# A change to a kernel

A Trainium2 kernel in raw Bass. Each change is traced through the code before it is run; then its result is given, and at the end why.

## The inputs

From the reference program:

~~~python
kernel_name = 'mk_xattn_ffn_d4_seqx_r8_6072d8'
~~~

The reference program's inputs, by name, type and shape:

~~~text
x: float32 [4, 512, 128]
ctx_1024: float32 [4, 32, 128]
mask_B_ik0: int32 [4]
mask_Bx1xSxS2_bk1: bool [4, 1, 512, 32]
L0_xattn_Wq: float32 [128, 512]
L0_xattn_Wk: float32 [128, 512]
L0_xattn_Wv: float32 [128, 512]
L0_xattn_Wo: float32 [512, 128]
L0_xattn_bo: float32 [128]
L0_ffn_gate_w: float32 [8, 128]
L0_ffn_gate_b: float32 [8]
L0_ffn_expert_bias: float32 [8]
L0_ffn_w1: float32 [8, 128, 512]
L0_ffn_b1: float32 [8, 512]
L0_ffn_w2: float32 [8, 512, 128]
L0_ffn_b2: float32 [8, 128]
L1_xattn_Wq: float32 [128, 128]
L1_xattn_Wk: float32 [128, 128]
L1_xattn_Wv: float32 [128, 128]
L1_xattn_Wo: float32 [128, 128]
L1_ffn_gate: float32 [128, 16]
L1_ffn_W1: float32 [16, 128, 256]
L1_ffn_b1: float32 [16, 256]
L1_ffn_W2: float32 [16, 256, 128]
L1_ffn_b2: float32 [16, 128]
L2_xattn_Wq: float32 [128, 128]
L2_xattn_bq: float32 [128]
L2_xattn_Wk: float32 [128, 128]
L2_xattn_bk: float32 [128]
L2_xattn_Wv: float32 [128, 128]
L2_xattn_bv: float32 [128]
L2_xattn_Wo: float32 [128, 128]
L2_xattn_bo: float32 [128]
L2_ffn_fast_b: float32 [16, 16]
L2_ffn_w_fc: float32 [512, 128]
L2_ffn_w_proj: float32 [128, 512]
L2_ffn_u: float32 [512, 16]
L2_ffn_v: float32 [16, 128]
L2_ffn_gate: float32 []
L3_xattn_Wq: float32 [128, 128]
L3_xattn_Wk: float32 [128, 128]
L3_xattn_Wv: float32 [128, 128]
L3_xattn_Wo: float32 [128, 128]
L3_ffn_signatures_raw: float32 [64, 128]
L3_ffn_knot_values: float32 [8]
L3_ffn_temperature: float32 [1]
L3_ffn_compress_w1: float32 [128, 32]
L3_ffn_compress_b1: float32 [32]
L3_ffn_compress_w2: float32 [32, 2]
L3_ffn_compress_b2: float32 [2]
L3_ffn_spline_w1: float32 [64, 2, 16]
L3_ffn_spline_b1: float32 [64, 16]
L3_ffn_spline_w2: float32 [64, 16, 1]
L3_ffn_spline_b2: float32 [64, 1]
L3_ffn_directions: float32 [64, 128]
L3_ffn_norm_gamma: float32 [128]
L3_ffn_norm_beta: float32 [128]
L3_ffn_output_scale: float32 [1]
~~~

## The kernel

This version passes the check below. Parts that the changes do not touch are left out, as marked.

~~~python
from contextlib import ExitStack
import concourse.bass as bass
from concourse import mybir
F32 = mybir.dt.float32
F32R = mybir.dt.float32r
U8 = mybir.dt.uint8
I32 = mybir.dt.int32
ALU = mybir.AluOpType
ACT = mybir.ActivationFunctionType
AX_X = mybir.AxisListType.X
P = 128
B, S, D = 4, 512, 128
W = S // P
SK = 32
# ... lines 15 to 17 left out
VC = HC * DH + HC
EPS = 1e-5
BIG = 3.0e38
MOE = {1: (8, 4), 3: (16, 2)}
TOPK = {1: 1, 3: 3}
# ... lines 23 to 26 left out
T = B * W
# ... lines 28 to 35 stand in the diff
def build(nc, A, out):
    ctx = ExitStack()
    with ctx:
        def sb(name, cols, parts=P, dt=F32):
# ... lines 40 to 45 stand in the diff
        ident = sb("ident", P)
# ... lines 47 to 66 left out
        A0 = sb("A0", B * 256)
        VW0 = sb("VW0", B * W * P)
        bo_row = {0: sb("bo0", 512, parts=1)}
        bo4 = sb("bo4", P)
# ... lines 71 to 77 stand in the diff
        wo = {l: sb(f"wo{l}", P) for l in AL}
# ... lines 79 to 85 left out
        cap6 = sb("cap6", B * W * SK)
        mask_u8 = sb("mask_u8", B * W * SK, dt=U8)
        neg3 = sb("neg3", B * W * SK)
        mx = sb("mx", 2 * H)
        e_sb = sb("e_sb", 2 * 512)
        eT = sb("eT", 2 * 512)
        p0, pT0 = e_sb[:, 0:2 * 256], eT[0:64, :]
        rs = sb("rs", 2 * H)
        on = sb("on", S)
# ... lines 95 to 99 left out
        b1 = {l: sb(f"b1_{l}", MOE[l][0] * MOE[l][1]) for l in MOE}
# ... lines 101 to 141 stand in the diff
        xs, ys = h_sb[:, 0:BODY * P], h_sb[:, BODY * P:2 * BODY * P]
        xn_all = h_sb[:, B * S:2 * B * S]
        yg = {1: [vZ[:, b * S:(b + 1) * S] for b in range(B)],
# ... lines 145 to 184 left out
        s_c0 = sem("s_c0")
# ... lines 186 to 189 left out
        s_set = sem("s_set")
# ... lines 191 to 205 left out
        s_aB = sem("s_aB")
# ... lines 207 to 226 left out
        s_gsub = sem("s_gsub")
        s_gexp = sem("s_gexp")
        s_gate = sem("s_gate")
        s_rank = sem("s_rank")
        s_sel = sem("s_sel")
        s_slot = sem("s_slot")
# ... lines 233 to 239 stand in the diff
        s_xs = [sem(f"s_xs{r}") for r in range(2)]
        s_xt = sem("s_xt")
        s_xc = sem("s_xc")
        s_wc = sem("s_wc")
        s_hh = sem("s_hh")
        s_hr = sem("s_hr")
        s_my = sem("s_my")
        s_yb = sem("s_yb")
        s_ys = [sem(f"s_ys{r}") for r in range(2)]
        s_gat = [sem(f"s_gat{b}") for b in range(B)]
# ... lines 250 to 259 left out
        def tile_of(buf, i, n=P):
            return buf[:, i * n:(i + 1) * n]
# ... lines 262 to 267 left out
        def rank_bank(l, b):
            return bank[6] if l == 1 else bank[2 + b]
# ... lines 270 to 272 left out
        tile_before = {1: 0, 3: SLOT_TILES[1]}
        gather_before = {1: 0, 3: 16 * T * TOPK[1]}
# ... lines 275 to 285 stand in the diff
        def _(sp):
            def load(s, dst, src):
                sp.dma_start(dst, src).then_inc(s, 16)
                loads[s.name] = loads.get(s.name, 0) + 16
# ... lines 290 to 299 left out
            load(s_c0, mask4[:, :], A["mask4"])
            load(s_c0, desc[:, :], A["desc"])
# ... lines 302 to 308 stand in the diff
                load(s_x[b], tile_of(x, b, S).rearrange("p (w f) -> p w f", w=W),
# ... lines 310 to 342 left out
            load(s_c7, temp[:, 0:1], rows(A["L3_ffn_temperature"]))
# ... lines 344 to 358 stand in the diff
                if l == 1:
                    load(s_wall, wall[:, 0:E * C * P].rearrange("p (e f) -> p e f", e=E), A[f"w1_{l}"].rearrange("e p f -> p e f"))
                    load(s_wall, wall[:, WHALF:WHALF + E * C * P].rearrange("p (e f) -> p e f", e=E), A[f"w2_{l}"].rearrange("e p f -> p e f"))
                    sp.wait_ge(s_pp, 8)
                else:
# ... lines 364 to 381 stand in the diff
                             tile_of(y7, b, S).rearrange("p (w f) -> p w f", w=W)).then_inc(s_out, 16)
            sp.wait_ge(s_out, 16 * B)
        @block.gpsimd
        def _(pool):
            nc.gpsimd.memset(mhalf[:, :], -0.5).then_inc(s_set, 1)
            nc.gpsimd.memset(onerow[:, :], 1.0).then_inc(s_set, 1)
            nc.gpsimd.memset(ones[:, :], 1.0).then_inc(s_res, 1)
            nc.gpsimd.memset(vZ[:, :], 0.0).then_inc(s_set, 1)
            nc.gpsimd.memset(neg3[:, :], NEG3).then_inc(s_set, 1)
# ... lines 391 to 399 stand in the diff
                if n:
# ... lines 401 to 403 left out
                pool.wait_ge(s_pw, n + 1)
# ... lines 405 to 426 stand in the diff
                                        tile_of(x, b, S).rearrange("p (w f) -> p w f", w=W),
                                        bo4[:, :].unsqueeze(1).to_broadcast([P, W, D]), ALU.add).then_inc(s_bo, 1)
# ... lines 429 to 503 left out
        def _(dve):
# ... lines 505 to 541 left out
            v.tensor_copy(ctxR[:, :].rearrange("p (b r j) -> p b r j", b=B, r=HC),
                          ctxT[:, :].rearrange("p (b j) -> p b j", b=B).unsqueeze(2).to_broadcast([P, B, HC, SK])).then_inc(s_hc, 1)
            dve.wait_ge(s_pp, 1)
            v.tensor_copy(kT0[:, :], bank[0][:, :]).then_inc(s_pv, 1)
            dve.wait_ge(s_pp, 2)
            dve.wait_ge(s_set, 9)
            vz = vZ[:, :].rearrange("p (c t h j) -> p c t h j", c=4, t=B * W, h=H0)
            for c in range(4):
                for r in range(2):
                    i = v.tensor_copy(vz[64 * r:64 * r + 64, c, :, 2 * c + r, :],
# ... lines 552 to 628 left out
            def prepare7(stage):
                if stage == 1:
                    prepare7_clusters()
                    return
                dve.wait_ge(s_c7, loads["s_c7"])
                v.tensor_scalar(sgq[:, 0:NT], raw[:, :], 0.3, None, ALU.is_gt)
                v.tensor_scalar(sgq[:, NT:2 * NT], raw[:, :], -0.3, None, ALU.is_lt)
                dve.drain()
                v.tensor_tensor(sgq[:, 0:NT], sgq[:, 0:NT], sgq[:, NT:2 * NT], ALU.subtract)
                dve.drain()
                v.tensor_tensor(sgq[:, 0:NT], sgq[:, 0:NT], raw[:, :], ALU.subtract)
                dve.drain()
                sigs = rhs7[:, CL:CL + NT]
                v.tensor_tensor(sigs, raw[:, :], sgq[:, 0:NT], ALU.add)
                dve.drain()
# ... lines 644 to 677 left out
            def first_largest(one, vals, n, tiles=T):
                w_ = [P, tiles, n]
                most, largest = gred[:, 0:tiles], gred[:, tiles:2 * tiles]
                v.tensor_reduce(most, vals, AX_X, ALU.max)
                dve.drain()
                v.tensor_tensor(one, vals, most.unsqueeze(2).to_broadcast(w_), ALU.is_equal)
                dve.drain()
                v.tensor_tensor(one, one, desc[:, 16 - n:16].unsqueeze(1).to_broadcast(w_), ALU.mult)
                dve.drain()
                v.tensor_reduce(largest, one, AX_X, ALU.max)
                dve.drain()
                v.tensor_tensor(one, one, largest.unsqueeze(2).to_broadcast(w_), ALU.is_equal)
                dve.drain()
            def gating(l, b):
                E = MOE[l][0]
                w_ = [P, W, E]
                def tiles(buf):
                    return buf[:, 0:W * E].rearrange("p (w e) -> p w e", w=W)
                if l == 1:
                    dve.wait_ge(s_g, b + 1)
                    if b == 0:
                        dve.wait_ge(s_cm, loads["s_cm"])
                    v.tensor_tensor(tiles(gv), tiles(bank[1]), gb[:, :].unsqueeze(1).to_broadcast(w_), ALU.add).then_inc(s_gr, 1)
# ... lines 701 to 810 stand in the diff
# ... lines 811 to 834 left out
            normed(7, 3, tile_of(xn_all, 3, S))
            gating(1, 2)
# ... lines 837 to 842 stand in the diff
# ... lines 843 to 873 left out
            def period(l, t):
                if 0 <= t + 1 < T:
                    max_sub(l, t + 1)
                if t >= 3 and t % 2 and t < T + 3:
                    normalise(l, (t - 3) // 2)
                if l == 2 and t in (3, 7):
                    b = (t + 5) // W
                    add_experts(1, b)
                    stats_of(norm_no(2, b), b)
                if l == 4 and t in (0, 4, 8):
                    b = (t + 4) // W
                    add_experts(3, b)
                    stats_of(norm_no(4, b), b)
                if l == 6 and t == 1:
                    stats_of(norm_no(6, 3), 3)
                if t >= 8 and t % W == 0 and t < 8 + T:
                    b = t // W - 2
                    add_y(l, b)
                    stats_of(norm_no(l + 1, b), b)
            def add_experts(l, b):
# ... lines 894 to 898 left out
                else:
                    for k in range(K):
                        if k:
                            dve.drain()
                        for w in range(W):
                            t = b * W + w
                            i = v.scalar_tensor_tensor(tile_of(x, t), tile_of(yg[3][b], w * K + k), gk[:, k * T + t:k * T + t + 1],
                                                       tile_of(x, t), ALU.mult, ALU.add)
# ... lines 907 to 931 stand in the diff
# ... lines 932 to 934 left out
                dve.wait_ge(s_es, 1 if l == 1 else 2)
                for i in range(SLOT_TILES[l] // BODY):
                    body(i)
                experts = v_loads(es_late[0:1, bass.ds(SLOT_TILES[l], 2)], E)
# ... lines 939 to 942 left out
            def v_loads(src, E):
# ... lines 944 to 962 stand in the diff
# ... lines 963 to 972 left out
            period(2, 20)
            route(3, 1)
# ... lines 975 to 982 stand in the diff
# ... lines 983 to 1112 left out
        def _(act):
# ... lines 1114 to 1191 left out
            def prepare(l, stage):
                i_l = AL.index(l)
                if stage == 0:
                    if l == 2:
                        act.wait_ge(s_ca, loads["s_ca"])
                    act.wait_ge(s_k, i_l + 1)
                    if l == 4:
                        a.activation(kT[:, :], bank[0][:, 0:P], ACT.Identity, bias=bk[:, 0:1]).then_inc(s_kT, 1)
                    else:
                        a.copy(kT[:, :], bank[0][:, 0:P]).then_inc(s_kT, 1)
                else:
                    b = stage - 1
                    act.wait_ge(s_a, 4 * i_l + b + 1)
# ... lines 1205 to 1211 stand in the diff
                        act.wait_ge(s_hh, s + (tb - 1))
                    a.copy(tile_of(xsT, u % 2), bank[4 + u % 2][:, 0:P]).then_inc(s_xc, 1)
                def relu(s, u, e):
                    act.wait_ge(s_hh, s + (tb + 1))
# ... lines 1216 to 1221 left out
                def experts_of(at, count):
                    _, values = nc.values_load_multi_w_load_instructions(es_late[0:1, bass.ds(at, count)], engines=(mybir.EngineType.Activation,), min_val=0, max_val=E - 1,
                                                                         skip_runtime_bounds_check_because="a minimum on the chip bounds them")
                    return values
                def body(i):
                    experts = experts_of(i * BODY + 1, BODY)
                    for u in range(BODY):
                        s = i * BODY + u
# ... lines 1230 to 1269 stand in the diff
                    act.wait_ge(s_h5, b * 4 + (c + 1))
# ... lines 1271 to 1327 left out
        def _(pe):
# ... lines 1329 to 1381 left out
            def logits(l, b):
                E = MOE[l][0]
# ... lines 1384 to 1390 left out
            def ranks(l, b):
                E = MOE[l][0]
                out_ = rank_bank(l, b)
                pe.wait_ge(s_sel, (b + 1) if l == 1 else B + b + 1)
                if l == 1 and b:
                    pe.wait_ge(s_rk, b)
                mm(out_[:, 0:(W + 1) * E], tri[:, :], gsel[:, 0:(W + 1) * E], start=True, stop=False, skip_group_check=True)
                for t in range(W):
# ... lines 1399 to 1404 stand in the diff
            w_scores(0)
# ... lines 1406 to 1427 left out
            transposes(7, tile_of(xn_all, 3, S))
# ... lines 1429 to 1434 stand in the diff
                pe.wait_ge(s_xn, n + 1)
# ... lines 1436 to 1478 left out
            def period(l, t):
                if 0 <= t + 2 < T:
                    scores(l, t + 2)
                if t >= 6 and t % W == 2 and t < 6 + T:
                    o_turn(l, (t - 6) // W)
                if 0 <= t < T:
                    e_turn(l, t)
                if t >= 7 and t % W == 3 and t < 7 + T:
                    project(l, (t - 7) // W)
                if 0 <= t - 1 < T:
                    outputs(l, t - 1)
                if l in (2, 4) and t in (0, 4, 8):
                    turn_x(l, (t + 4) // W)
                if l == 6 and t == 3:
                    turn_x(6, 3)
                if t >= 10 and t % W == 2 and t < 10 + T:
                    turn_x(l + 1, (t - 10) // W)
                if l == 2 and t >= 12 and t % W == 0:
                    logits(3, (t - 12) // W)
            def prepare(l, stage):
# ... lines 1499 to 1510 left out
                else:
# ... lines 1512 to 1515 left out
                    elif b > 1:
                        pe.wait_ge(s_aB, 4 * i_l + b - 1)
                    mm(bank[b % 2][:, :], wq[l][:, :], kB[:, b * 512:(b + 1) * 512], start=True, stop=True).then_inc(s_a, 1)
            def prepare5(stage):
# ... lines 1520 to 1526 stand in the diff
                    i.then_inc(s_pp, 1)
                    if stage == 1:
                        mm(bank[0][0:16, 0:P], fbT[:, :], v5[:, :], start=True, stop=True).then_inc(s_pp, 1)
                else:
                    pe.wait_ge(s_pv, 12)
# ... lines 1532 to 1542 stand in the diff
                def hidden(s, u, early):
                    pe.wait_ge(s_wc, s + (tb + 1))
                    pe.wait_ge(s_xc, s + (tb + 1))
# ... lines 1546 to 1552 stand in the diff
                                                                         skip_runtime_bounds_check_because="a minimum on the chip bounds them")
                    return values
                def second(s, u, early, e):
                    pe.wait_ge(s_hr, s + (tb + 1))
# ... lines 1557 to 1562 left out
                def body(i):
                    experts = experts_of(i * BODY, BODY)
                    for u in range(BODY):
                        s = i * BODY + u
                        turn(i, s, u, s < 2)
                        if s >= 1:
# ... lines 1569 to 1576 stand in the diff
                for i in range(SLOT_TILES[l] // BODY):
                    body(i)
                hidden(last, BODY - 1, False)
                experts = experts_of(SLOT_TILES[l], 2)
# ... lines 1581 to 1593 stand in the diff
            pe.wait_ge(s_aB, 4)
# ... lines 1595 to 1605 left out
# ... lines 1606 to 1613 stand in the diff
                for c in range(4):
                    if b:
                        pe.wait_ge(s_r5, b * 4 + (c - 3))
                    mm(bank[2 + c][:, :], tile_of(wfcT, c), tile_of(xnT_all, b, S), start=True, stop=True).then_inc(s_h5, 1)
# ... lines 1618 to 1692 left out
def constants(np):
# ... lines 1694 to 1701 left out
    q, k = np.arange(P)[:, None], np.arange(SK)[None, :]
# ... lines 1703 to 1711 stand in the diff
        "mask4": (rows[:, None] // SK == np.arange(HC)[None, :]).astype(f),
        "iota": np.tile(np.arange(16, dtype=f), (P, 1)),
        "desc": np.tile(np.arange(16, 0, -1).astype(f), (P, 1)),
        "cap4": np.where(k > q, f(-BIG), f(BIG)).astype(f),
    }
def kernel(**inputs):
# ... lines 1718 to 1725 left out
    A = constants(np)
# ... lines 1727 to 1730 left out
        A[name] = lay(I[name])
# ... lines 1732 to 1745 left out
    for l, name in ((1, "L0_ffn_"), (3, "L1_ffn_")):
        E, C = MOE[l]
# ... lines 1748 to 1765 left out
~~~

## The check

Each version is built for the chip and then run in the instruction-level simulator with its race detector on. The run must end, and the outputs must be finite and agree with the reference within bounds. A version can fail by a data race, a semaphore race, a deadlock, NaN or inf, wrong values, a read of memory that it has not written, or a refusal by the build. The simulator fills memory that was never written with NaN and refuses most reads of bytes that still belong to an earlier tile. The race detector takes semaphore waits and drains, with what follows from them, as order. Queue order serves between TensorE's matmuls and transposes, except in the row-tile case below; on another engine it does not order a compute instruction's write after an earlier compute instruction's read, whatever the distance. It also counts as data races, when nothing orders them, two engines on one PSUM bank and 32-partition quadrant, reads included; two matmuls from different row tiles of one tiling mode into one bank and quadrant; and two Pool instructions in which different Q7 cores both read or both write the same 16 partitions, the cores being counted from each operand's start partition. A wait on an engine's compute instruction covers its earlier compute instructions. Most reads of SBUF or PSUM bytes last written under another tensor's name are refused, padding included.

## Change 1, to the kernel above

~~~diff
--- before.py
+++ after.py
@@ -28,8 +28,8 @@
 GT = 4
 BODY = 2 * GT
 SLOT_TILES = {l: -(-(T * TOPK[l] + MOE[l][0] - 1) // BODY) * BODY for l in MOE}
-RING = {l: 8 // MOE[l][1] for l in MOE}
-LIMIT = {l: [min(SLOT_TILES[l], (512 * TOPK[l] * (b + 1) + MOE[l][0] * (P - 1)) // P) for b in range(B)] for l in MOE}
+RING = 4
+REGION = T
 GRID = 16
 TAB = 4 * GRID + 1 + D
 COMP = 32
@@ -40,6 +40,8 @@
             return ctx.enter_context(nc.sbuf_tensor(name, [parts, cols], dt))
         def sem(name):
             return ctx.enter_context(nc.semaphore(name))
+        def tile_of_(buf, i, n):
+            return buf[:, i * n:(i + 1) * n]
         x = sb("x", B * S)
         bank = [ctx.enter_context(nc.psum_tensor(f"bank{i}", [P, 512], F32)) for i in range(8)]
         xT_ps, s_ps, e_ps, o_ps, y_ps = bank[0], bank[2:4], bank[4:6], [bank[6], bank[1]], bank[7]
@@ -71,7 +73,7 @@
         wqs = sb("wqs", 2)
         m0 = sb("m0", 32)
         r0 = sb("r0", 32)
-        AL = (2, 6, 4)
+        AL = (2, 4, 6)
         wq = {l: sb(f"wq{l}", P) for l in AL}
         wk = {l: sb(f"wk{l}", P) for l in AL}
         wv = {l: sb(f"wv{l}", P) for l in AL}
@@ -101,41 +103,37 @@
         r5 = sb("r5", 2 * S)
         s_sb = sb("s_sb", 2 * 512)
         lg3 = sb("lg3", T * 16)
-        gates = {l: sb(f"gates{l}", T * MOE[l][0]) for l in MOE}
         gv = sb("gv", W * 16)
-        gt = sb("gt", W * 16)
         gsel = sb("gsel", (W + 1) * 16)
-        choice = [sb(f"choice{k}", W * 16) for k in range(3)]
-        top = sb("top", W * 8)
+        choice = sb("choice", 3 * W * 16)
+        top = sb("top", T * 8)
         top_i = sb("top_i", W * 8, dt=mybir.dt.uint32)
         top_f = sb("top_f", W * 8)
         iota = sb("iota", 16)
         gk = sb("gk", 3 * T)
         gred = sb("gred", T * 2)
         tri = sb("tri", P)
-        before = sb("before", 16 * 16)
+        upto = sb("upto", 16 * 16)
         full = sb("full", 16)
-        number = sb("number", 64, parts=1)
-        room, last_end = sb("room", 16), sb("last_end", 16)
-        need, base1, jump = sb("need", 16), sb("base1", 16), sb("jump", 16)
+        number = sb("number", 1)
+        base0, base = sb("base0", 16), sb("base", 16)
+        count = sb("count", 16)
         ntile = sb("ntile", 16)
-        first = sb("first", 16)
         ends = sb("ends", 16)
-        none = sb("none", 16)
         cmp_ = sb("cmp_", 256)
-        rk = sb("rk", (W + 1) * 16)
-        over_ = sb("over_", W * 16)
+        reach = sb("reach", 2 * 16)
+        at_f = sb("at_f", 2)
+        of_f = sb("of_f", 2)
         slot_at = sb("slot_at", W * 16)
         slot_k = sb("slot_k", 3 * W * 16)
         slot_f = sb("slot_f", 3 * W)
         slots = sb("slots", 3 * T, dt=I32)
-        esc = A0[0:1, 0:64 * 16]
-        es_n, es_t, es_f = sb("es_n", 64, parts=1), sb("es_t", 64, parts=1), sb("es_f", 64, parts=1)
+        at_list = sb("at_list", 64, parts=1, dt=I32)
         es_late = sb("es_late", 72, parts=1, dt=I32)
         zero = sb("zero", GT * P)
         wall = sb("wall", 2 * 4096)
         WHALF = 4096
-        w1s = e_sb
+        w1s = {1: [e_sb[:, 0:512], e_sb[:, 512:1024], eT[:, 0:512], eT[:, 512:1024]], 3: [tile_of_(e_sb, i, 256) for i in range(4)]}
         xsT = on
         hT = r5
         h_sb = sb("h_sb", 2 * 4 * S)
@@ -233,7 +231,10 @@
         s_es = sem("s_es")
         s_gr = sem("s_gr")
         s_rk = sem("s_rk")
-        s_zero = sem("s_zero")
+        s_gd = sem("s_gd")
+        s_zero = {l: sem(f"s_zero{l}") for l in MOE}
+        s_tl = sem("s_tl")
+        s_tlP = sem("s_tlP")
         s_wall = sem("s_wall")
         s_b2l = sem("s_b2l")
         s_sc_x = sem("s_sc_x")
@@ -275,11 +276,11 @@
         landed = {1: 16 * W * TOPK[1], 3: 16 * W * (TOPK[1] + TOPK[3])}
         def norm_no(l, b):
             return 4 * l + b
-        NSL = max(SLOT_TILES.values())
-        xbuf = nc.dram_tensor("xbuf", (NSL * P, D), F32, kind="Internal").ap()
-        ybuf = nc.dram_tensor("ybuf", (NSL * P, D), F32, kind="Internal").ap()
-        def groups(buf):
-            return buf.rearrange("(g w p) f -> p g w f", w=GT, p=P)
+        def list_bank(l):
+            return bank[7]
+        NR = 16 * REGION
+        xbuf = nc.dram_tensor("xbuf", (NR * P, D), F32, kind="Internal").ap()
+        ybuf = nc.dram_tensor("ybuf", (NR * P, D), F32, kind="Internal").ap()
         loads = {}
         block = ctx.enter_context(nc.Block())
         @block.sync
@@ -302,7 +303,8 @@
             load(s_c0, iota[:, :], A["iota"])
             load(s_c0, bo_row[0][:, :], A["bo0"])
             load(s_c0, tri[:, :], A["tri"])
-            load(s_c0, before[:, :], A["before"])
+            load(s_c0, upto[:, :], A["upto"])
+            load(s_c0, base0[:, :], A["base0"])
             load(s_c0, full[:, :], A["full"])
             load(s_c0, number[:, :], A["number"])
             for b in range(B):
@@ -344,15 +346,21 @@
             load(s_c7, oscale[:, :], rows(A["L3_ffn_output_scale"]))
             load(s_c7, gamma[:, :], rows(A["L3_ffn_norm_gamma"]))
             load(s_c7, beta[:, :], rows(A["L3_ffn_norm_beta"]))
-            sp.wait_ge(s_set, 9)
-            for g in range(NSL // GT):
-                load(s_zero, groups(xbuf)[:, g], zero[:, :].rearrange("p (w f) -> p w f", w=GT))
-            def group_load(l, g, r):
-                sp.dma_start(xs[:, r * GT * P:(r + 1) * GT * P].rearrange("p (w f) -> p w f", w=GT),
-                             groups(xbuf)[:, bass.ds(g, 1)].rearrange("p g w f -> p (g w) f")).then_inc(s_xs[r], 16)
-            def group_store(l, g, r):
-                sp.dma_start(groups(ybuf)[:, bass.ds(g, 1)].rearrange("p g w f -> p (g w) f"),
-                             ys[:, r * GT * P:(r + 1) * GT * P].rearrange("p (w f) -> p w f", w=GT)).then_inc(s_ys[r], 16)
+            sp.wait_ge(s_set, 8)
+            NZ = 16 * P
+            def clear(l, i):
+                load(s_zero[l], xbuf[i * NZ:(i + 1) * NZ].rearrange("(p a r) f -> p a (r f)", p=P, r=GT),
+                     zero[:, :].unsqueeze(1).to_broadcast([P, NZ // (P * GT), GT * P]))
+            for i in range(8):
+                clear(1, i)
+            def tiles_of(i):
+                _, values = nc.values_load_multi_w_load_instructions(at_list[0:1, bass.ds(i * BODY, BODY)], engines=(mybir.EngineType.SP,), min_val=0, max_val=NR - 1,
+                                                                     skip_runtime_bounds_check_because="minimums on the chip bound them")
+                return values
+            def tile_load(at, u):
+                sp.dma_start(tile_of(xs, u), xbuf[bass.ds(at * P, P)]).then_inc(s_xs[u // GT], 16)
+            def tile_store(at, u):
+                sp.dma_start(ybuf[bass.ds(at * P, P)], tile_of(ys, u)).then_inc(s_ys[u // GT], 16)
             for l in MOE:
                 E, C = MOE[l]
                 tb = tile_before[l]
@@ -364,18 +372,25 @@
                     load(s_wall, wall[:, 0:E * C * P].rearrange("p (e f) -> p e f", e=E), A[f"w1_{l}"].rearrange("e p f -> p e f"))
                     load(s_wall, wall[:, WHALF:WHALF + E * C * P].rearrange("p (e f) -> p e f", e=E), A[f"w2_{l}"].rearrange("e p f -> p e f"))
                 load(s_b2l, b2all[:, 0:E * P], rows(A["L0_ffn_b2" if l == 1 else "L1_ffn_b2"].rearrange("e f -> (e f)")))
+                if l == 1:
+                    for i in range(8, 16):
+                        clear(3, i)
+                sp.wait_ge(s_es, 1 if l == 1 else 2)
+                now = tiles_of(0)
                 sp.wait_ge(s_sc_x, gather_before[l] + 16 * T * TOPK[l])
-                for r in range(2):
-                    group_load(l, r, r)
+                for u in range(BODY):
+                    tile_load(now[u], u)
                 for i in range(1, SLOT_TILES[l] // BODY):
-                    for r in range(2):
-                        sp.wait_ge(s_xt, i * BODY + (tb - BODY + GT * (r + 1)))
-                        group_load(l, i * 2 + r, r)
-                        sp.wait_ge(s_yb, i * BODY + (tb - BODY + GT * (r + 1)))
-                        group_store(l, i * 2 + (r - 2), r)
-                for r in range(2):
-                    sp.wait_ge(s_yb, tb + SLOT_TILES[l] - BODY + GT * (r + 1))
-                    group_store(l, SLOT_TILES[l] // GT - 2 + r, r)
+                    after = tiles_of(i)
+                    for u in range(BODY):
+                        sp.wait_ge(s_xt, tb + (i - 1) * BODY + u + 1)
+                        tile_load(after[u], u)
+                        sp.wait_ge(s_yb, tb + (i - 1) * BODY + u + 1)
+                        tile_store(now[u], u)
+                    now = after
+                for u in range(BODY):
+                    sp.wait_ge(s_yb, tb + SLOT_TILES[l] - BODY + u + 1)
+                    tile_store(now[u], u)
             for b in range(B):
                 sp.wait_ge(s_o7, b + 1)
                 sp.dma_start(out[b].rearrange("(w p) f -> p w f", p=P),
@@ -391,9 +406,8 @@
             nc.gpsimd.memset(cap6[:, :], BIG).then_inc(s_set, 1)
             nc.gpsimd.memset(zero[:, :], 0.0).then_inc(s_set, 1)
             nc.gpsimd.memset(gsel[:, :], 0.0).then_inc(s_set, 1)
-            nc.gpsimd.memset(none[:, :], 0.0).then_inc(s_set, 1)
             nc.gpsimd.memset(es_late[:, :], 0).then_inc(s_set, 1)
-            pool.wait_ge(s_set, 9)
+            pool.wait_ge(s_set, 8)
             pool.wait_ge(s_res, 1)
             def power(n):
                 pool.wait_ge(s_var, n + 1)
@@ -405,22 +419,21 @@
                 nc.gpsimd.tensor_tensor(nmr[:, :], nmr[:, :], rstd[:, :], ALU.mult).then_inc(s_rstd, 1)
             def scatter(l, b, part):
                 pool.wait_ge(s_slot, (b + 1) if l == 1 else B + b + 1)
-                if l == 1 and b == 0:
-                    pool.wait_ge(s_zero, loads["s_zero"])
+                if b == 0 and part == 0:
+                    pool.wait_ge(s_zero[l], loads[s_zero[l].name])
                 for w in (2 * part, 2 * part + 1):
                     for k in range(TOPK[l]):
                         t = b * W + w
-                        nc.gpsimd.indirect_dma_start(xbuf[0:LIMIT[l][b] * P], bass.IndirectOffsetOnAxis(slots[:, k * T + t:k * T + t + 1], 0), tile_of(xn_all, t), None).then_inc(s_sc_x, 16)
+                        nc.gpsimd.indirect_dma_start(xbuf[0:MOE[l][0] * REGION * P], bass.IndirectOffsetOnAxis(slots[:, k * T + t:k * T + t + 1], 0), tile_of(xn_all, t), None).then_inc(s_sc_x, 16)
             def gather(l, b, part):
                 K = TOPK[l]
-                groups_needed = SLOT_TILES[l] // GT
-                if part == 0:
+                if b == 0 and part == 0:
                     for r in range(2):
-                        pool.wait_ge(s_ys[r], 16 * (tile_before[l] // BODY + (groups_needed + 1 - r) // 2))
+                        pool.wait_ge(s_ys[r], 16 * GT * (tile_before[l] + SLOT_TILES[l]) // BODY)
                 for w in (2 * part, 2 * part + 1):
                     for k in range(K):
                         c = k * T + b * W + w
-                        nc.gpsimd.indirect_dma_start(tile_of(yg[l][b], w * K + k), None, ybuf[0:LIMIT[l][b] * P], bass.IndirectOffsetOnAxis(slots[:, c:c + 1], 0)).then_inc(s_gat[b], 16)
+                        nc.gpsimd.indirect_dma_start(tile_of(yg[l][b], w * K + k), None, ybuf[0:MOE[l][0] * REGION * P], bass.IndirectOffsetOnAxis(slots[:, c:c + 1], 0)).then_inc(s_gat[b], 16)
             def add_bo(b):
                 pool.wait_ge(s_xn, norm_no(4, b) + 1)
                 nc.gpsimd.tensor_tensor(tile_of(x, b, S).rearrange("p (w f) -> p w f", w=W),
@@ -701,110 +714,89 @@
                     dve.drain()
                     v.tensor_tensor(tiles(gv), tiles(gv), eb[:, :].unsqueeze(1).to_broadcast(w_), ALU.add)
                     dve.drain()
-                    first_largest(tiles(choice[0]), tiles(gv), E, W)
-                    v.tensor_copy(tiles(gsel), tiles(choice[0])).then_inc(s_sel, 1)
+                    first_largest(tiles(choice), tiles(gv), E, W)
+                    v.tensor_copy(tiles(gsel), tiles(choice)).then_inc(s_sel, 1)
                     return
-                logit = lg3[:, b * W * E:(b + 1) * W * E].rearrange("p (w e) -> p w e", w=W)
-                most, total = gred[:, 0:W], gred[:, W:2 * W]
                 dve.wait_ge(s_lg, b + 1)
-                v.tensor_reduce(most, logit, AX_X, ALU.max)
-                dve.drain()
-                v.tensor_tensor(tiles(gv), logit, most.unsqueeze(2).to_broadcast(w_), ALU.subtract).then_inc(s_gsub, 1)
-                dve.wait_ge(s_gexp, b + 1)
-                v.tensor_reduce(total, tiles(gv), AX_X, ALU.add)
-                dve.drain()
-                v.reciprocal(total, total)
-                dve.drain()
-                v.tensor_tensor(tiles(gv), tiles(gv), total.unsqueeze(2).to_broadcast(w_), ALU.mult)
-                dve.drain()
-                for w in range(W):
-                    v.max(top[:, w * 8:(w + 1) * 8], gv[:, w * E:(w + 1) * E])
-                dve.drain()
-                for w in range(W):
-                    v.max_index(top_i[:, w * 8:(w + 1) * 8], top[:, w * 8:(w + 1) * 8], gv[:, w * E:(w + 1) * E])
-                tops = top[:, :].rearrange("p (w k) -> p w k", w=W)
-                v.tensor_reduce(total, tops[:, :, 0:3], AX_X, ALU.add)
+                for w in range(W):
+                    t = b * W + w
+                    v.max(tile_of(top, t, 8), tile_of(lg3, t, E))
+                dve.drain()
+                for w in range(W):
+                    t = b * W + w
+                    v.max_index(tile_of(top_i, w, 8), tile_of(top, t, 8), tile_of(lg3, t, E))
                 dve.drain()
                 v.tensor_copy(top_f[:, :], top_i[:, :])
-                v.tensor_scalar(total, total, 1e-12, None, ALU.max)
-                dve.drain()
-                of = top_f[:, :].rearrange("p (w k) -> p w k", w=W)
+                dve.drain()
+                ranked = top_f[:, :].rearrange("p (w k) -> p k w", w=W)[:, 0:3]
+                chosen = choice[:, :].rearrange("p (k w e) -> p k w e", k=3, w=W)
                 for k in range(3):
-                    v.tensor_tensor(tiles(choice[k]), iota[:, :].unsqueeze(1).to_broadcast(w_), of[:, :, k:k + 1].to_broadcast(w_), ALU.is_equal)
-                v.reciprocal(total, total)
-                dve.drain()
-                v.tensor_tensor(tiles(gsel), tiles(choice[0]), tiles(choice[1]), ALU.add)
-                v.tensor_tensor(gk[:, :].rearrange("p (k t) -> p t k", k=3)[:, b * W:(b + 1) * W], tops[:, :, 0:3],
-                                total.unsqueeze(2).to_broadcast([P, W, 3]), ALU.mult)
-                dve.drain()
-                v.tensor_tensor(tiles(gsel), tiles(gsel), tiles(choice[2]), ALU.add).then_inc(s_sel, 1)
+                    v.tensor_tensor(chosen[:, k], iota[:, :].unsqueeze(1).to_broadcast(w_), ranked[:, k].unsqueeze(2).to_broadcast(w_), ALU.is_equal)
+                dve.drain()
+                v.tensor_reduce(gsel[:, 0:W * E], choice[:, :].rearrange("p (k n) -> p n k", k=3), AX_X, ALU.add).then_inc(s_sel, 1)
             def route(l, b):
                 E = MOE[l][0]
-                K, NS, n = TOPK[l], SLOT_TILES[l], W * E
+                K, n = TOPK[l], W * E
+                if b == 0:
+                    v.tensor_copy(base[:, 0:E], base0[:, 0:E])
+                    dve.drain()
                 dve.wait_ge(s_rank, (b + 1) if l == 1 else B + b + 1)
-                v.tensor_copy(rk[:, 0:n + E], rank_bank(l, b)[:, 0:n + E]).then_inc(s_rk, 1)
-                if b == 0:
-                    v.tensor_copy(room[:, 0:E], none[:, 0:E])
-                    v.tensor_copy(last_end[:, 0:E], none[:, 0:E])
-                    v.tensor_copy(es_f[:, :], none[0:1, 0:1].to_broadcast([1, 64]))
-                dve.drain()
-                rank = rk[:, 0:n].rearrange("p (w e) -> p w e", w=W)
-                total = rk[:, n:n + E]
-                def wide(a):
-                    return a[:, 0:E].unsqueeze(1).to_broadcast([P, W, E])
-                over = over_[:, 0:n].rearrange("p (w e) -> p w e", w=W)
-                at = slot_at[:, 0:n].rearrange("p (w e) -> p w e", w=W)
-                v.tensor_tensor(need[:, 0:E], total, room[:, 0:E], ALU.subtract)
-                v.scalar_tensor_tensor(base1[:, 0:E], last_end[:, 0:E], -1.0, room[:, 0:E], ALU.add, ALU.subtract)
-                v.tensor_tensor(over, rank, wide(room), ALU.is_gt)
-                dve.drain()
-                past = cmp_[:, 0:E * 4].rearrange("p (e m) -> p e m", e=E)
-                v.tensor_tensor(past, need[:, 0:E].unsqueeze(2).to_broadcast([P, E, 4]), full[:, 0:4].unsqueeze(1).to_broadcast([P, E, 4]), ALU.is_gt)
-                v.tensor_tensor(at, rank, wide(base1), ALU.add)
-                dve.drain()
-                v.tensor_reduce(ntile[:, 0:E], past, AX_X, ALU.add)
-                dve.drain()
-                earlier = cmp_[:, 0:E * E].rearrange("p (e f) -> p e f", e=E)
-                v.tensor_tensor(earlier, ntile[:, 0:E].unsqueeze(1).to_broadcast([P, E, E]),
-                                before[:, :].rearrange("p (e f) -> p e f", e=16)[:, 0:E, 0:E], ALU.mult)
-                dve.drain()
-                v.tensor_reduce(first[:, 0:E], earlier, AX_X, ALU.add)
-                v.scalar_tensor_tensor(room[:, 0:E], ntile[:, 0:E], float(P), need[:, 0:E], ALU.mult, ALU.subtract)
-                dve.drain()
-                if b:
-                    v.tensor_scalar(first[:, 0:E], first[:, 0:E], ends[:, E - 1:E], None, ALU.add)
-                    dve.drain()
-                v.scalar_tensor_tensor(jump[:, 0:E], first[:, 0:E], float(P), last_end[:, 0:E], ALU.mult, ALU.subtract)
-                v.tensor_tensor(ends[:, 0:E], first[:, 0:E], ntile[:, 0:E], ALU.add)
-                dve.drain()
-                v.tensor_tensor(over, over, wide(jump), ALU.mult)
-                v.scalar_tensor_tensor(need[:, 0:E], ends[:, 0:E], float(P), last_end[:, 0:E], ALU.mult, ALU.subtract)
-                dve.drain()
-                v.tensor_tensor(at, at, over, ALU.add)
-                v.scalar_tensor_tensor(need[:, 0:E], ntile[:, 0:E], 0.0, need[:, 0:E], ALU.is_gt, ALU.mult)
-                dve.drain()
-                for k in range(K):
-                    v.tensor_tensor(slot_k[:, k * n:(k + 1) * n], slot_at[:, 0:n], choice[k][:, 0:n], ALU.mult)
-                v.tensor_tensor(last_end[:, 0:E], last_end[:, 0:E], need[:, 0:E], ALU.add)
+                placed = rank_bank(l, b)
+                v.tensor_tensor(slot_at[:, 0:n].rearrange("p (w e) -> p w e", w=W), placed[:, 0:n].rearrange("p (w e) -> p w e", w=W),
+                                base[:, 0:E].unsqueeze(1).to_broadcast([P, W, E]), ALU.add)
+                dve.drain()
+                v.tensor_tensor(slot_k[:, 0:K * n].rearrange("p (k n) -> p k n", k=K), choice[:, 0:K * n].rearrange("p (k n) -> p k n", k=K),
+                                slot_at[:, 0:n].unsqueeze(1).to_broadcast([P, K, n]), ALU.mult)
+                v.tensor_tensor(base[:, 0:E], base[:, 0:E], placed[:, n:n + E], ALU.add).then_inc(s_rk, 1)
                 dve.drain()
                 v.tensor_reduce(slot_f[:, 0:K * W], slot_k[:, 0:K * n].rearrange("p (t e) -> p t e", e=E), AX_X, ALU.add)
                 dve.drain()
                 v.tensor_copy(slots[:, :].rearrange("p (k t) -> p k t", k=3)[:, 0:K, b * W:(b + 1) * W],
                               slot_f[:, 0:K * W].rearrange("p (k w) -> p k w", k=K)).then_inc(s_slot, 1)
-                reached = esc[:, 0:NS * E].rearrange("p (s e) -> p s e", e=E)
-                v.tensor_tensor(reached, number[:, 0:NS].unsqueeze(2).to_broadcast([1, NS, E]), ends[0:1, 0:E].unsqueeze(1).to_broadcast([1, NS, E]), ALU.is_ge)
-                dve.drain()
-                v.tensor_reduce(es_n[:, 0:NS], reached, AX_X, ALU.add)
-                dve.drain()
-                v.tensor_scalar(es_t[:, 0:NS], es_n[:, 0:NS], float(E), -float(E), ALU.is_ge, ALU.mult)
-                v.tensor_tensor(es_f[:, 0:NS], es_f[:, 0:NS], es_n[:, 0:NS], ALU.add)
-                dve.drain()
-                v.tensor_tensor(es_f[:, 0:NS], es_f[:, 0:NS], es_t[:, 0:NS], ALU.add)
-                dve.drain()
-                if b == B - 1:
-                    v.tensor_scalar(es_f[:, 0:NS], es_f[:, 0:NS], float(E - 1), None, ALU.min)
-                    dve.drain()
-                    v.tensor_copy(es_late[:, 2:NS + 2], es_f[:, 0:NS]).then_inc(s_es, 1)
+            def slot_list(l):
+                E, NS = MOE[l][0], SLOT_TILES[l]
+                many = cmp_[0:NS, 0:E * 16].rearrange("p (e m) -> p e m", e=E)
+                summed = cmp_[0:NS, 0:E * E].rearrange("p (e f) -> p e f", e=E)
+                v.tensor_tensor(count[0:NS, 0:E], base[0:NS, 0:E], base0[0:NS, 0:E], ALU.subtract)
+                dve.drain()
+                v.tensor_tensor(many, count[0:NS, 0:E].unsqueeze(2).to_broadcast([NS, E, 16]), full[0:NS, :].unsqueeze(1).to_broadcast([NS, E, 16]), ALU.is_gt)
+                dve.drain()
+                v.tensor_reduce(ntile[0:NS, 0:E], many, AX_X, ALU.add)
+                dve.drain()
+                v.tensor_tensor(summed, ntile[0:NS, 0:E].unsqueeze(1).to_broadcast([NS, E, E]),
+                                upto[:, :].rearrange("p (e f) -> p e f", e=16)[0:NS, 0:E, 0:E], ALU.mult)
+                dve.drain()
+                v.tensor_reduce(ends[0:NS, 0:E], summed, AX_X, ALU.add)
+                dve.drain()
+                v.tensor_scalar(reach[0:NS, 0:E], ends[0:NS, 0:E], number[0:NS, 0:1], None, ALU.is_le)
+                dve.drain()
+                v.tensor_tensor(reach[0:NS, E:2 * E], reach[0:NS, 0:E], ntile[0:NS, 0:E], ALU.mult)
+                dve.drain()
+                v.tensor_reduce(at_f[0:NS, 0:2], reach[0:NS, 0:2 * E].rearrange("p (i e) -> p i e", i=2), AX_X, ALU.add)
+                dve.drain()
+                v.tensor_scalar(of_f[0:NS, 0:1], at_f[0:NS, 0:1], float(E - 1), None, ALU.min)
+                v.tensor_scalar(of_f[0:NS, 1:2], at_f[0:NS, 1:2], -1.0, number[0:NS, 0:1], ALU.mult, ALU.add)
+                dve.drain()
+                v.tensor_scalar(of_f[0:NS, 1:2], of_f[0:NS, 1:2], float(REGION - 1), None, ALU.min)
+                dve.drain()
+                v.scalar_tensor_tensor(of_f[0:NS, 1:2], of_f[0:NS, 0:1], float(REGION), of_f[0:NS, 1:2], ALU.mult, ALU.add).then_inc(s_tl, 1)
+                dve.wait_ge(s_tlP, 1 if l == 1 else 2)
+                v.tensor_copy(es_late[:, 2:NS + 2], list_bank(l)[0:1, 0:NS])
+                v.tensor_copy(at_list[:, 0:NS], list_bank(l)[0:1, 64:64 + NS]).then_inc(s_es, 1)
+            def gate_weights(stage):
+                tops = top[:, :].rearrange("p (t k) -> p t k", k=8)[:, :, 0:3]
+                gk_ = gk[:, :].rearrange("p (k t) -> p t k", k=3)
+                if stage == 0:
+                    v.tensor_tensor(gk_, tops, tops[:, :, 0:1].to_broadcast([P, T, 3]), ALU.subtract).then_inc(s_gsub, 1)
+                    return
+                dve.wait_ge(s_gexp, 1)
+                v.tensor_reduce(gred[:, 0:T], gk_, AX_X, ALU.add)
+                dve.drain()
+                v.tensor_scalar(gred[:, 0:T], gred[:, 0:T], 1e-12, None, ALU.max)
+                dve.drain()
+                v.reciprocal(gred[:, 0:T], gred[:, 0:T])
+                dve.drain()
+                v.tensor_tensor(gk_, gk_, gred[:, 0:T].unsqueeze(2).to_broadcast([P, T, 3]), ALU.mult)
             for b in range(1, B):
                 dve.wait_ge(s_x[b], 16)
             norm(1, 1)
@@ -837,6 +829,7 @@
             route(1, 2)
             gating(1, 3)
             route(1, 3)
+            slot_list(1)
             def max_sub(l, t):
                 g = att_before[l] * W + t
                 s = s_ps[t % 2][:, :].rearrange("p (h j) -> p h j", h=H)
@@ -907,25 +900,30 @@
                 i.then_inc(s_gad, 1)
             def moe(l):
                 E, C = MOE[l]
-                tb, R, n = tile_before[l], RING[l], MOE[l][1] * P
+                tb, n = tile_before[l], MOE[l][1] * P
                 def add_bias(s, u, e):
                     dve.wait_ge(s_my, s + (tb + 1))
                     v.tensor_tensor(tile_of(ys, u), bank[6 + u % 2][:, 0:P], b2all[:, bass.ds(e * P, P)], ALU.add).then_inc(s_yb, 1)
+                def weight(s, e):
+                    if s >= RING:
+                        dve.wait_ge(s_hh, s + (tb + 1 - RING))
+                    v.tensor_copy(w1s[l][s % RING], wall[:, bass.ds(e * n, n)]).then_inc(s_wc, 1)
                 def body(i):
-                    experts = v_loads(es_late[0:1, bass.ds(i * BODY, BODY + 2)], E)
+                    experts = v_loads(es_late[0:1, bass.ds(i * BODY, BODY + 4)], E)
+                    if i == 0:
+                        weight(0, experts[2])
+                        weight(1, experts[3])
                     for u in range(BODY):
                         s = i * BODY + u
-                        if s >= R:
-                            dve.wait_ge(s_hh, s + (tb + 1 - R))
-                        v.tensor_copy(w1s[:, (u % R) * n:(u % R + 1) * n], wall[:, bass.ds(experts[u + 2] * n, n)]).then_inc(s_wc, 1)
+                        if s + 2 < SLOT_TILES[l]:
+                            weight(s + 2, experts[u + 4])
                         if s >= 2:
-                            if (u - 2) % GT == 0 and i:
-                                dve.wait_ge(s_ys[(u - 2) // GT], i * 16 + 16 * (tb // BODY))
+                            if (u - 2) % GT == 0 and s >= BODY + 2:
+                                dve.wait_ge(s_ys[(u - 2) % BODY // GT], 16 * GT * (tb // BODY + (s - 2) // BODY))
                             add_bias(s - 2, (u - 2) % BODY, experts[u])
                         if u % 2:
                             dve.drain()
-                        if l == 1:
-                            beside(s)
+                        beside(l, s)
                 if l == 1:
                     dve.wait_ge(s_wall, 32)
                     dve.wait_ge(s_b2l, 16)
@@ -944,19 +942,15 @@
                 _, values = nc.values_load_multi_w_load_instructions(src, engines=(mybir.EngineType.DVE,), min_val=0, max_val=E - 1,
                                                                         skip_runtime_bounds_check_because="a minimum on the chip bounds them")
                 return values
-            def beside(s):
-                if s == 3:
-                    prepare(6, 0)
-                if s in (4, 5, 6, 7):
-                    prepare(6, s - 3)
-                if s == 8:
-                    prepare(6, 5)
-                if s in (9, 10, 13, 14, 17, 19):
-                    prepare5((9, 10, 13, 14, 17, 19).index(s))
-                if s in (18, 20):
-                    prepare7((s - 18) // 2)
-                if s == 22:
-                    v.copy_predicated(cap6[:, :], mask_u8[:, :], neg3[:, :])
+            def beside(l, s):
+                if l == 1:
+                    if s in (3, 5, 9, 12, 16, 19):
+                        prepare5((3, 5, 9, 12, 16, 19).index(s))
+                    if s in (20, 22):
+                        prepare7((s - 20) // 2)
+                else:
+                    if s in (4, 12):
+                        gate_weights((s - 4) // 8)
             for stage in range(6):
                 prepare(2, stage)
             moe(1)
@@ -975,8 +969,11 @@
             for b in (2, 3):
                 gating(3, b)
                 route(3, b)
-            for stage in range(6):
-                prepare(4, stage)
+            slot_list(3)
+            for l in (4, 6):
+                for stage in range(6):
+                    prepare(l, stage)
+            v.copy_predicated(cap6[:, :], mask_u8[:, :], neg3[:, :])
             moe(3)
             def squares(b):
                 for c in range(4):
@@ -1205,7 +1202,7 @@
                     a.copy(aB[l][:, b * 512:(b + 1) * 512], bank[b % 2][:, :]).then_inc(s_aB, 1)
             def moe(l):
                 E, C = MOE[l]
-                tb, R = tile_before[l], RING[l]
+                tb = tile_before[l]
                 def rows(s, u, early):
                     act.wait_ge(s_xt, s + (tb + 1))
                     if not early or tb:
@@ -1230,40 +1227,26 @@
                         rows(s, u, s < 2)
                         if s >= 1:
                             relu(s - 1, (u - 1) % BODY, experts[u])
-                        if l == 1:
-                            beside(s)
+                        if l == 3 and s == 6:
+                            gate_exp()
                 act.wait_ge(s_es, 1 if l == 1 else 2)
                 for i in range(SLOT_TILES[l] // BODY):
                     body(i)
                 relu(SLOT_TILES[l] - 1, BODY - 1, experts_of(SLOT_TILES[l] + 1, 1)[0])
                 normed(l + 1, 0)
                 turned(l + 1, 0)
-            def beside(s):
-                if s == 2:
-                    prepare(6, 0)
-                if s in (6, 8, 10, 12):
-                    prepare(6, s // 2 - 2)
+            def gate_exp():
+                act.wait_ge(s_gsub, 1)
+                a.activation(gk[:, :], gk[:, :], ACT.Exp).then_inc(s_gexp, 1)
             act.wait_ge(s_cm, loads["s_cm"])
             for stage in range(5):
                 prepare(2, stage)
             moe(1)
-            def gate_exp(b):
-                act.wait_ge(s_gsub, b + 1)
-                a.activation(gv[:, :], gv[:, :], ACT.Exp).then_inc(s_gexp, 1)
-            for t in range(-1, 14):
+            for t in range(-1, 26):
                 period(2, t)
-            gate_exp(0)
-            for t in range(14, 18):
-                period(2, t)
-            gate_exp(1)
-            for t in range(18, 22):
-                period(2, t)
-            gate_exp(2)
-            for t in range(22, 26):
-                period(2, t)
-            gate_exp(3)
-            for stage in range(5):
-                prepare(4, stage)
+            for l in (4, 6):
+                for stage in range(5):
+                    prepare(l, stage)
             moe(3)
             def relu5(b):
                 for c in range(4):
@@ -1399,6 +1382,12 @@
                     i = mm(out_[:, (t + 1) * E:(W + 1) * E].rearrange("p (n e) -> p n e", e=E), ones[:, :],
                            gsel[:, t * E:(t + 1) * E].unsqueeze(1).to_broadcast([P, W - t, E]), start=False, stop=(t == W - 1), skip_group_check=True)
                 i.then_inc(s_rank, 1)
+            def slot_list(l):
+                NS = SLOT_TILES[l]
+                pe.wait_ge(s_tl, 1 if l == 1 else 2)
+                for i in range(2):
+                    m = mm(list_bank(l)[0:1, i * 64:i * 64 + NS], of_f[0:NS, i:i + 1], ident[0:NS, 0:NS], start=True, stop=True)
+                m.then_inc(s_tlP, 1)
             pe.wait_ge(s_pv, 8)
             transposes(0)
             transposes(1)
@@ -1429,6 +1418,7 @@
             ranks(1, 2)
             logits(1, 3)
             ranks(1, 3)
+            slot_list(1)
             def turn_x(l, b):
                 n = norm_no(l, b)
                 src = {3: tile_of(xn_all, b, S), 7: tile_of(xn7, b, S)}.get(l, xn)
@@ -1520,7 +1510,7 @@
                 if stage < 2:
                     if stage == 0:
                         pe.wait_ge(s_c5, loads["s_c5"])
-                        pe.wait_ge(s_aB, 8)
+                        pe.wait_ge(s_aB, 4)
                     pe.wait_ge(s_pv, 9 + stage)
                     for c in range(4):
                         i = nc.tensor.transpose(tile_of(bank[stage], c), tile_of(ab, c), ident[:, :])
@@ -1532,11 +1522,11 @@
                     mm(bank[1][:, :], t1[:, :], u5T[:, :], start=True, stop=True).then_inc(s_pp, 1)
             def moe(l):
                 E, C = MOE[l]
-                tb, R = tile_before[l], RING[l]
+                tb = tile_before[l]
                 n = C * P
                 def turn(i, s, u, early):
                     if u % GT == 0:
-                        pe.wait_ge(s_xs[u // GT], i * 16 + (16 * (tb // BODY) + 16))
+                        pe.wait_ge(s_xs[u // GT], 16 * GT * (i + tb // BODY + 1))
                     if not early or tb:
                         pe.wait_ge(s_xc, s + (tb - 1))
                     nc.tensor.transpose(bank[4 + u % 2][:, 0:P], tile_of(xs, u), ident[:, :]).then_inc(s_xt, 1)
@@ -1546,7 +1536,7 @@
                     if not early or tb:
                         pe.wait_ge(s_hr, s + (tb - 1))
                     for c in range(C):
-                        h = mm(tile_of(bank[2 + u % 2], c), w1s[:, (u % R) * n + c * P:(u % R) * n + (c + 1) * P], tile_of(xsT, u % 2), start=True, stop=True)
+                        h = mm(tile_of(bank[2 + u % 2], c), tile_of(w1s[l][s % RING], c), tile_of(xsT, u % 2), start=True, stop=True)
                     h.then_inc(s_hh, 1)
                 def experts_of(at, count):
                     _, values = nc.values_load_multi_w_load_instructions(es_late[0:1, bass.ds(at, count)], engines=(mybir.EngineType.PE,), min_val=0, max_val=E - 1,
@@ -1569,8 +1559,8 @@
                             hidden(s - 1, (u - 1) % BODY, s < 3)
                         if s >= 2:
                             second(s - 2, (u - 2) % BODY, s < 4, experts[u])
-                        if l == 1:
-                            beside(s)
+                        if l == 1 and s in (7, 14, 18):
+                            prepare5((7, 14, 18).index(s))
                 last = SLOT_TILES[l] - 1
                 pe.wait_ge(s_es, 1 if l == 1 else 2)
                 pe.wait_ge(s_wall, 32 if l == 1 else 64)
@@ -1581,13 +1571,6 @@
                 second(last - 1, BODY - 2, False, experts[0])
                 second(last, BODY - 1, False, experts[1])
                 turn_x(l + 1, 0)
-            def beside(s):
-                if s == 2:
-                    prepare(6, 0)
-                if s in (6, 8, 10, 12):
-                    prepare(6, s // 2 - 2)
-                if s in (12, 16, 18):
-                    prepare5((12, 16, 18).index(s))
             for stage in range(5):
                 prepare(2, stage)
             moe(1)
@@ -1606,8 +1589,10 @@
             for t in range(22, 25):
                 period(2, t)
             ranks(3, 3)
-            for stage in range(5):
-                prepare(4, stage)
+            slot_list(3)
+            for l in (4, 6):
+                for stage in range(5):
+                    prepare(l, stage)
             moe(3)
             def hidden5(b):
                 pe.wait_ge(s_xnT, norm_no(5, b) + 1)
@@ -1703,9 +1688,10 @@
     e = np.arange(16)
     return {
         "tri": (rows[:, None] <= rows[None, :]).astype(f),
-        "before": np.tile((e[None, :] < e[:, None]).astype(f).reshape(1, 256), (P, 1)),
+        "upto": np.tile((e[None, :] <= e[:, None]).astype(f).reshape(1, 256), (P, 1)),
+        "base0": np.tile(e.astype(f) * (REGION * P) - 1, (P, 1)),
         "full": np.tile(np.arange(16, dtype=f) * P, (P, 1)),
-        "number": np.arange(64, dtype=f)[None],
+        "number": np.arange(P, dtype=f)[:, None],
         "ident": np.eye(P, dtype=f),
         "peT": np.ascontiguousarray(pe.T),
         "mask16": (rows[:, None] // DH == np.arange(H)[None, :]).astype(f),
~~~

### Trace

1. Hunks in order.
 - Constants: `RING = 4` and `REGION = T` (16) replace the per-layer ring and `LIMIT`. `tile_of_` is added and `AL` becomes (2, 4, 6).
 - Buffers: `gates`, `gt`, `rk`, `room`, `none`, `es_f` and others go. `choice` merges, `top` grows to T*8, and `upto`, `base0`, `base`, `count`, `reach`, `at_f`, `of_f`, `at_list` arrive. `w1s` becomes rings over `e_sb` and `eT`.
 - Semaphores: `s_zero` splits by layer; `s_gd`, `s_tl`, `s_tlP` are new.
 - DRAM: `xbuf`, `ybuf` become 16*REGION tiles; `list_bank` is bank 7.
 - SP: `wait_ge(s_set, 8)` instead of 9, sixteen clears, and per-tile loads and stores at register addresses.
 - Pool: the memset of `none` is removed and its wait becomes 8; scatter and gather use region bounds.
 - DVE: `gating`, `route` rewritten; `slot_list`, `gate_weights` added; `moe` gets `weight`; `prepare(6)` moves.
 - ACT: `gate_exp` moves into `moe(3)`. PE: `slot_list` added and `prepare` moved.
 - Host: `upto`, `base0`, and `number` as a column.

2. Slot sizes. SLOT_TILES[1] = ceil((16+7)/8)*8 = 24, and SLOT_TILES[3] = ceil((48+15)/8)*8 = 64. `at_list` has 64 columns, and SP's last read is 56 to 63. `es_late` has 72, and DVE's last read is 56 to 67 with `BODY + 4`, which fits.

3. Rings. For l = 1, n = 512: four views are the two halves of `e_sb` and of `eT`, each 1024 wide. For l = 3, n = 256: four views fill `e_sb`. Is a view overwritten while PE reads it? `weight(s)` for s = 4 waits `s_hh >= tb + 1`, which is `hidden(0)`. For s = 63 in layer 3, the wait is 24 + 60 = 84, the 60th hidden of that layer, which is slot 59 and the same view. This is closed by `dve.wait_ge(s_hh, s + (tb + 1 - RING))`.

4. The SP load semaphore. Eight tiles per trip put 4 * 16 = 64 on each `s_xs[r]`. PE waits 16*4*(i + tb//8 + 1): 64 at i = 0, 128 at i = 1, and 256 at the first trip of layer 3 (tb = 24). The counts agree. A trip's reloads wait `s_xt`, one per tile, so SP's first reload of a group needs PE to have passed that group's full count.

5. Clears. NZ = 2048 rows, so sixteen clears cover 32768 = NR*P rows. Layer 1 scatters into 8*16*128 = 16384 rows, exactly clears 0 to 7. Layer 3 also uses the upper half, and pool waits on `s_zero[3]`. No row of `xbuf` is read unwritten. The source `zero` is 512 columns wide, matching GT*P.

6. `slot_list` operands. `of_f[0:NS, i:i+1]` is the stationary operand with K = NS, and `ident[0:NS, 0:NS]` is the moving one. The output is a [1, NS] row in bank 7 at columns 0 and 64, inside one 2 KiB bank. The two single matmuls both use start, and the second clears only written-bits, not data, as the Trainium skill's PSUM page states. Both values survive to the DVE copies, which wait `s_tlP`.

7. Surplus slots. With all experts reached, `of_f[0]` clamps to E - 1 and the tile number is s minus the total of tiles, clamped to 15. Could this name a tile already given to the last expert? If the last expert owns tile 0, then the first surplus slot names it again. Two SP stores then write the same `ybuf` tile with no wait for the first one's completion between them, ordered only by SP's issue; the Trainium skill's DMA page says such DMAs are not ordered. This is a possible data race inside the MoE store loop, depending on the counts.

8. The removed memset. Pool's increments of `s_set` before the change, all printed: `mhalf` 1, `onerow` 2, `vZ` 3, `neg3` 4, `cap6` 5, `zero` 6, `gsel` 7, `none` 8, `es_late` 9 (`ones` goes to `s_res`). The old `pool.wait_ge(s_set, 9)` matches this sum. The change deletes `memset(none...)`, so the total becomes 8, and the waits of SP and Pool are lowered to 8.

9. Does any other wait on `s_set` remain? On DVE, in the printed text between the diff's hunks, after `v.tensor_copy(kT0[:, :], bank[0][:, :]).then_inc(s_pv, 1)` stand `dve.wait_ge(s_pp, 2)` and `dve.wait_ge(s_set, 9)`. The diff jumps from the hunk at line 405 to the one at line 701, so this line, near 547, is unaltered. It asks for 9, and 8 arrive.

10. Could a ninth increment come from elsewhere? No diff line adds one; every added `then_inc` names another semaphore. The left-out parts are the same in both versions. An increment from another engine hidden there would have let the old waits for 9 be met before Pool's own nine memsets, against their evident use as full count and the passing race check. Nothing printed supplies it.

11. What stops. DVE is an in-order stream, so it never issues the `vZ` copies that follow, nor `s_pv` beyond its earlier value. PE's `pe.wait_ge(s_pv, 8)` before `transposes(0)` depends on those copies. Routing, `s_es`, and SP's wait on `s_es` are never reached, and `s_out` never reaches 16*B. The stop comes long before the store race of step 7.

12. Other new places, briefly. `base` is initialised at b = 0 before use. `s_rk` is raised by the second read of the rank bank, after a drain that followed the first. `top` is kept for all sixteen tiles until `gate_weights` reads it at s = 4, and `gate_exp` on ACT at s = 6 waits `s_gsub`. Nothing here is met before step 9.

13. Weighing. The unreachable DVE wait is certain on every schedule and early in the kernel; the duplicate stores are data-dependent and come after it. No build refusal appears in the operands examined. The forecast is a hang at `dve.wait_ge(s_set, 9)` with the semaphore at 8.

Verdict before the run: it deadlocks (chance of passing: 3 in 100).

### Result

The version deadlocked.

~~~text
DeadlockException: Deadlock detected!
simulate(): machine quiescent with 64 timeline(s) still parked — deadlock:
  core 0 I-1221: parked on SemWait { wait: SyncWait { sync_type: semaphore, id: 114, ant_name: Some("s_var"), wait_mode: sem_ge_imm, wait_value: Some(2), wait_reg: None }, receive_overhead_ns: 8 }
  core 0 I-126: parked on SemWait { wait: SyncWait { sync_type: semaphore, id: 111, ant_name: Some("s_pp"), wait_mode: sem_ge_imm, wait_value: Some(8), wait_reg: None }, receive_overhead_ns: 0 }
  core 0 I-1912: parked on SemWait { wait: SyncWait { sync_type: semaphore, id: 109, ant_name: Some("s_set"), wait_mode: sem_ge_imm, wait_value: Some(9), wait_reg: None }, receive_overhead_ns: 7 }
  core 0 I-5285: parked on SemWait { wait: SyncWait { sync_type: semaphore, id: 117, ant_name: Some("s_xT"), wait_mode: sem_ge_imm, wait_value: Some(1), wait_reg: None }, receive_overhead_ns: 8 }
[cut]
~~~

## Trying a fix

Steps 8 to 11 found it: the message's s_set wait for 9 (I-1912) is the unaltered `dve.wait_ge(s_set, 9)`, while deleting `memset(none...)` leaves 8. The other printed waits already say 8, so this wait must follow. The message is cut after four entries.

~~~diff
--- before.py
+++ after.py
@@ -558,5 +558,5 @@
             v.tensor_copy(kT0[:, :], bank[0][:, :]).then_inc(s_pv, 1)
             dve.wait_ge(s_pp, 2)
-            dve.wait_ge(s_set, 9)
+            dve.wait_ge(s_set, 8)
             vz = vZ[:, :].rearrange("p (c t h j) -> p c t h j", c=4, t=B * W, h=H0)
             for c in range(4):
~~~

Eight is again the full printed count, so the wait still covers the memset of `vZ` and every later Pool memset up to `es_late`, and DVE goes on. The main risk is step 7, which the hang hid: a surplus slot restarts at tile 0 of the last expert, so two nearby `tile_store` calls may write one `ybuf` tile unordered. Left-out waits on `s_set` are a smaller risk. Chance of passing: 50 in 100.

The patched version failed with a data race.

~~~text
RaceCondition: Single-core race (core 0)
WRITE(ybuf) without proper synchronization with prior op WRITE(ybuf) that updates s_ys1 to 144, but this WRITE only waited on s_ys1 >= 128. Both are SDMA packets (numbered per (queue, engine) ring, over the whole run, in the order their producers registered them): prior is packets on HWDGE queue of SP (qSPDynamicHW) engines 0,1,2,3,4,5,6,7,8,9,10,11,12,13,14,15 (#125 on engine 0); current is packets on HWDGE queue of SP (qSPDynamicHW) engines 0,1,2,3,4,5,6,7,8,9,10,11,12,13,14,15 (#126 on engine 0): same ring (engine 0), but no packet from #125 up to (not including) #126 carries DMB or WB, and [cut]
[cut]
~~~

### A second try, on top of the first

The first fault is gone: its cause and patch held, and the store race of step 7, which the hang hid, now shows. The message, cut at its end, names two `ybuf` writes on SP's queue, one raising `s_ys1` to 144, the other having waited only for 128. Two layer 1 trips give 2 * 64 = 128, so 144 is the next store of that group, slot 20, and the conflicting one likely slot 21. At a surplus slot `at_f` column 1 sums all experts' tiles, so the number restarts at 0 in expert E - 1, whose own tile 0 was just stored. The added reduce over all E columns of `reach` sets this off. Surplus slots must continue behind the last expert's tiles: leaving its column out makes the subtrahend the tiles before it. An extra SP wait would only order duplicate stores.

~~~diff
--- before.py
+++ after.py
@@ -773,5 +773,5 @@
                 v.tensor_tensor(reach[0:NS, E:2 * E], reach[0:NS, 0:E], ntile[0:NS, 0:E], ALU.mult)
                 dve.drain()
-                v.tensor_reduce(at_f[0:NS, 0:2], reach[0:NS, 0:2 * E].rearrange("p (i e) -> p i e", i=2), AX_X, ALU.add)
+                v.tensor_reduce(at_f[0:NS, 0:2], reach[0:NS, 0:2 * E].rearrange("p (i e) -> p i e", i=2)[:, :, 0:E - 1], AX_X, ALU.add)
                 dve.drain()
                 v.tensor_scalar(of_f[0:NS, 0:1], at_f[0:NS, 0:1], float(E - 1), None, ALU.min)
~~~

Owned slots keep their numbers, because the last expert's end is reached only by surplus slots, whose expert is E - 1 either way. Surplus tiles become distinct and stay in a region that is cleared before its scatter. One limit remains: numbers above REGION - 1 are clamped to 15, so a duplicate needs fewer than 8 tiles before the last expert in layer 1, or fewer than 48 in layer 3. Layer 3 is the less certain; a later fault may still be hidden. Chance of passing: 66 in 100.

The patched version passed the check.

The pass confirms that the wait for 8 and the last expert's omission from the sums suffice together for the checked inputs; the patched version was not run on a chip. The two patches together cure both faults for those inputs: the DVE wait matches the count, surplus slots get other tile numbers, no wait is added and nothing of the change is given up. The clamp to `REGION - 1` is another place to mend, since other counts could still make two surplus slots share a tile.

## Why change 1 failed

A `wait_ge` passes only when its semaphore reaches the value, as the code's use of it shows. Before the change Pool's nine counted memsets, the one of `none` among them, satisfied the DVE wait ahead of the `vz` copies. The patched wait for 8 is again the full count of the counted memsets that remain.

The second rule concerns the stores: within one ring a write after an earlier write is not ordered, so two DMA stores to one tile need a wait that covers the first one's completion. Before the change each slot had its own tile of `ybuf`, so the stores of one layer never met. The two stores that the check refused should have carried equal results, since both slots load one `xbuf` tile and use expert `E - 1`; the run shows a missing order, not wrong values.

A chip would hang too on the first fault (not run): the ninth increment does not exist there either, and the Trainium skill's page on debugging hangs names unsatisfiable semaphore waits as a cause.

The trace in hindsight. The forecast was right. Step 9 decided it, with the count in step 8. Step 10 excluded a hidden ninth increment in left-out lines by argument, and the deadlock message settles it. Step 11's claim that PE's wait for `s_pv` 8 needs the `vz` copies rested on a left-out increment.

Step 7's second fault was not reached in the first run. The first try removed the hang, and the race on `ybuf` then appeared as that step foresaw.

To carry over. When a change removes or adds an instruction that increments a counted semaphore, recount the increments and check every engine's wait on that semaphore, including waits in the unchanged lines between hunks. A hang can hide a later fault, so a race that the trace finds behind it still has to be mended.
